# A change to a kernel

A Trainium2 kernel in Tile for eight cores. Each change is traced through the code before it is run; then its result is given, and at the end why.

## The inputs

From the reference program:

~~~python
kernel_name = 'mk_seq_postln_d1_jaxref_r8_716fc8'
~~~

The reference program's inputs, by name, type and shape, before any split over the cores:

~~~text
L0_attn_x: bfloat16 [32, 256, 128]
L0_attn_W_q: bfloat16 [128, 64]
L0_attn_W_k: bfloat16 [128, 64]
L0_attn_W_v: bfloat16 [128, 64]
L0_attn_W_o: bfloat16 [64, 128]
L0_ffn_in_proj_w: bfloat16 [384, 128]
L0_ffn_in_proj_b: bfloat16 [384]
L0_ffn_out_proj_w: bfloat16 [128, 128]
L0_ffn_out_proj_b: bfloat16 [128]
L0_ffn_gate_w: bfloat16 [8, 128]
L0_ffn_gate_b: bfloat16 [8]
L0_ffn_expert_w: bfloat16 [8, 128, 128]
L0_ffn_expert_b: bfloat16 [8, 128]
L0_ffn_ln1_w: bfloat16 [128]
L0_ffn_ln1_b: bfloat16 [128]
L0_ffn_ln2_w: bfloat16 [128]
L0_ffn_ln2_b: bfloat16 [128]
~~~

## The kernel

This version passes the check below.

~~~python
import numpy as np
import ml_dtypes
from contextlib import ExitStack
from concourse import bass, mybir
BF = mybir.dt.bfloat16
FP = mybir.dt.float32
A = mybir.AluOpType
F = mybir.ActivationFunctionType
AX = mybir.AxisListType
S = 4
def input_shard_spec():
    return {"L0_attn_x": (("core_a", "core_b", "hbm"), None, None)}
def _tables():
    ident = np.eye(128, dtype=np.float32)
    i = np.arange(128)
    tri = (i[:, None] <= i[None, :]).astype(np.float32)
    tri384 = np.concatenate([tri, np.ones((128, 128), np.float32), tri], 1)
    ntri = np.where(i[:, None] <= i[None, :], 0.0, -1e30).astype(np.float32)
    inv = 1.0 / 10000.0 ** (np.arange(0, 8, 2, dtype=np.float32) / 8)
    ang = np.arange(256, dtype=np.float32)[None, :] * inv[(i % 8) // 2][:, None].astype(np.float32)
    kmask = np.zeros((128, 8), np.float32)
    kmask[i, (i % 64) // 8] = 1.0
    tie = np.zeros((128, 8), np.float32)
    tie[1] = -np.arange(8) * 2.0 ** -16
    sel01 = np.zeros((128, 128), np.float32)
    sel01[0:2] = 1.0
    cen = ident - 1.0 / 128
    parts = [("ident", ident), ("cen", cen), ("kmask", kmask), ("tie", tie), ("sel01", sel01), ("tri", tri384), ("ntri", ntri), ("cos", np.cos(ang)), ("sin", np.sin(ang))]
    off, n = {}, 0
    for k, v in parts:
        off[k] = (n, n + v.shape[1])
        n += v.shape[1]
    return np.concatenate([v for _, v in parts], 1).astype(ml_dtypes.bfloat16), off
def kernel(tc, ins, outs):
    nc = tc.nc
    out = outs[0]
    x = ins["L0_attn_x"]
    tab_np, off = _tables()
    tab_d = nc.inline_tensor(tab_np, name="tables")
    V, SC, PE, PO = nc.vector, nc.scalar, nc.tensor, nc.gpsimd
    with ExitStack() as es:
        cp = es.enter_context(tc.sbuf_pool(name="consts", bufs=1))
        wp = es.enter_context(tc.sbuf_pool(name="work", bufs=2))
        sp = es.enter_context(tc.sbuf_pool(name="small", bufs=6))
        psc = es.enter_context(tc.psum_pool(name="psc", bufs=3))
        ppv = es.enter_context(tc.psum_pool(name="ppv", bufs=1))
        pmm = es.enter_context(tc.psum_pool(name="pmm", bufs=4))
        tab = cp.tile([128, tab_np.shape[1]], BF, name="tab")
        xt = [cp.tile([128, 2, 128], BF, name=f"x{s}") for s in range(S)]
        wl = cp.tile([128, 3, 64], BF, name="wl")
        woz = cp.tile([128, 128], BF, name="woz")
        rows = cp.tile([128, 128], BF, name="rows")
        gb = cp.tile([128, 8], BF, name="gb")
        inw = cp.tile([128, 3, 128], BF, name="inw")
        ow = cp.tile([128, 128], BF, name="ow")
        ew = cp.tile([128, 8, 128], BF, name="ew")
        ones = cp.tile([128, 256], BF, name="ones")
        PO.memset(rows[:], 0.0)
        V.memset(ones[:], 1.0)
        V.memset(woz[64:128, :], 0.0)
        def row1(n):
            return ins["L0_ffn_" + n].rearrange("(a d) -> a d", a=1)
        i0 = off["tri"][0]
        nc.sync.dma_start(out=xt[0][:], in_=x[0].rearrange("(t p) d -> p t d", p=128))
        nc.scalar.dma_start(out=tab[:, 0:i0], in_=tab_d[:, 0:i0])
        nc.sync.dma_start(out=wl[:, 0, :], in_=ins["L0_attn_W_k"][:, :])
        nc.sync.dma_start(out=wl[:, 1, :], in_=ins["L0_attn_W_q"][:, :])
        nc.sync.dma_start(out=wl[:, 2, :], in_=ins["L0_attn_W_v"][:, :])
        nc.sync.dma_start(out=woz[0:64, :], in_=ins["L0_attn_W_o"][:, :])
        nc.scalar.dma_start(out=tab[:, i0:], in_=tab_d[:, i0:])
        nc.sync.dma_start(out=inw[:], in_=ins["L0_ffn_in_proj_w"].rearrange("(c o) i -> o c i", o=128))
        PO.dma_start(out=rows[8:11, :], in_=ins["L0_ffn_in_proj_b"].rearrange("(a d) -> a d", a=3))
        nc.sync.dma_start(out=xt[1][:], in_=x[1].rearrange("(t p) d -> p t d", p=128))
        PO.dma_start(out=rows[0:8, :], in_=ins["L0_ffn_expert_b"][:, :])
        for r, n in ((11, "out_proj_b"), (12, "ln1_w"), (13, "ln1_b"), (14, "ln2_w"), (15, "ln2_b")):
            PO.dma_start(out=rows[r : r + 1, :], in_=row1(n))
        PO.dma_start(out=rows[16:24, :], in_=ins["L0_ffn_gate_w"][:, :])
        nc.sync.dma_start(out=ow[:], in_=ins["L0_ffn_out_proj_w"][:, :])
        nc.sync.dma_start(out=ew[:], in_=ins["L0_ffn_expert_w"].rearrange("e f d -> f e d"))
        for s in range(2, S):
            nc.sync.dma_start(out=xt[s][:], in_=x[s].rearrange("(t p) d -> p t d", p=128))
        def tb(k):
            return tab[:, off[k][0] : off[k][1]]
        ident, cen, tri, cosT, sinT, sel01, ntri = tb("ident"), tb("cen"), tb("tri"), tb("cos"), tb("sin"), tb("sel01"), tb("ntri")
        V.tensor_copy(gb[:], tb("tie"))
        nc.sync.dma_start(out=gb[0:1, :], in_=ins["L0_ffn_gate_b"].rearrange("(a d) -> a d", a=1))
        kmask = cp.tile([128, 8], FP, name="kmask")
        V.tensor_copy(kmask[:], tb("kmask"))
        neghalf = cp.tile([128, 4], FP, name="neghalf")
        PO.memset(neghalf[:], -0.5)
        NB = 3
        qz = [cp.tile([128, 256], BF, name=f"qz{i}") for i in range(NB)]
        vz = [cp.tile([128, 256], BF, name=f"vz{i}") for i in range(NB)]
        q2 = [cp.tile([128, 2, 256], BF, name=f"q2{i}") for i in range(NB)]
        kM = [cp.tile([128, 8, 256], BF, name=f"kM{i}") for i in range(NB)]
        vaug = [cp.tile([128, 2, 16, 9], BF, name=f"vaug{i}") for i in range(NB)]
        NP = 4
        Pb = [cp.tile([128, 2, 4, 256], BF, name=f"P{i}") for i in range(NP)]
        gtp = [cp.tile([128, 2, 128], BF, name=f"gtp{i}") for i in range(NB)]
        def clear(i):
            V.memset(qz[i][64:128, :], 0.0)
            V.memset(vz[i][64:128, :], 0.0)
        def clear2(i):
            V.memset(q2[i][0:64, 1, :], 0.0)
            V.memset(q2[i][64:128, 0, :], 0.0)
            V.memset(vaug[i][:], 1.0)
        clear(0)
        zero = cp.tile([128, 2048], BF, name="zero")
        PO.memset(zero[:].bitcast(FP), 0.0)
        kds = [None] * S
        for i in range(1, S):
            kds[i] = tc.dram_tile([128, 2048], BF, name=f"kd{i}")[:]
        def clear_dram():
            for i in range(1, S):
                nc.sync.dma_start(out=kds[i], in_=zero[:])
        def sel(r):
            return ident[:, r : r + 1].to_broadcast([128, 128])
        wT = cp.tile([128, 5, 128], BF, name="wT")
        weT = cp.tile([128, 8, 128], BF, name="weT")
        owT = cp.tile([128, 128], BF, name="owT")
        cols = cp.tile([128, 24], FP, name="cols")
        gateT = cp.tile([128, 8], BF, name="gateT")
        w2b = cp.tile([128, 128], BF, name="w2b")
        crow = cp.tile([128, 128], BF, name="crow")
        rowsT = cp.tile([128, 128], BF, name="rowsT")
        rowsc = cp.tile([128, 128], BF, name="rowsc")
        inr = cp.tile([128, 2, 64, 2], BF, name="inr")
        def prep0():
            clear2(0)
            for i in range(NP):
                V.memset(Pb[i][:, 1, :, 0:128].bitcast(FP), 0.0)
            yield
            clear(1)
            V.memset(crow[:], 0.0)
            clear2(1)
            yield
            clear(2)
            clear2(2)
            yield
            for i in range(NB):
                V.memset(gtp[i][:].bitcast(FP), 0.0)
            yield
        def prep1():
            wsrc = inw[:, 0:2, :].rearrange("p c (i two) -> p c i two", two=2)
            PO.tensor_copy(inr[:, :, :, 0], wsrc[:, :, :, 1])
            V.tensor_scalar(inr[:, :, :, 1], wsrc[:, :, :, 0], -1.0, None, A.mult)
            p = pmm.tile([128, 5, 128], BF, name="mm")
            for c in range(3):
                PE.transpose(p[:, c, :], inw[:, c, :], ident)
            for c in range(2):
                PE.transpose(p[:, 3 + c, :], inr[:, c].rearrange("p i two -> p (i two)"), ident)
            SC.copy(wT[:], p[:])
            yield
            p = pmm.tile([128, 128], BF, name="mm")
            PE.transpose(p[:], rows[:], ident)
            V.tensor_copy(cols[:], p[:, 0:24])
            V.tensor_copy(rowsT[:], p[:])
            yield
        def prep2():
            V.tensor_copy(gateT[:], rowsT[:, 16:24])
            p = pmm.tile([128, 2, 128], FP, name="mm")
            PE.matmul(p[:, 0, :], ow[:], cen, start=True, stop=True)
            PE.matmul(p[:, 1, :], rowsT[:], cen, start=True, stop=True)
            SC.copy(owT[:], p[:, 0, :])
            SC.copy(rowsc[:], p[:, 1, :])
            yield
            p = pmm.tile([128, 2, 128], FP, name="mm")
            PE.matmul(p[:, 0, :], sel(14), rows[:], start=True, stop=True)
            PE.matmul(p[:, 1, :], rowsT[:, 10:11].to_broadcast([128, 128]), owT[:], start=True, stop=False)
            PE.matmul(p[:, 1, :], sel(11), rowsc[:], start=False, stop=True)
            V.tensor_copy(w2b[:], p[:, 0, :])
            V.tensor_copy(crow[0:1, :], p[0:1, 1, :])
            yield
            for h in range(2):
                p = pmm.tile([128, 4, 128], FP, name="mm")
                for e in range(4):
                    PE.matmul(p[:, e, :], ew[:, 4 * h + e, :], cen, start=True, stop=True)
                SC.copy(weT[:, 4 * h : 4 * h + 4, :], p[:])
                yield
        def rstd(mv):
            ve = sp.tile([128, 2], FP, name="ve")
            V.tensor_scalar(ve[:], mv[:, :, 1], 1e-5, None, A.add)
            r = sp.tile([128, 2], FP, name="r")
            PO.tensor_tensor(r[:], ve[:], neghalf[:, 0:2], A.pow)
            return r
        def stats(src):
            mv = sp.tile([128, 2, 2], FP, name="mv")
            for t in range(2):
                st = sp.tile([128, 6], FP, name="st")
                V.bn_stats(st[:], src[:, t, :])
                V.bn_aggr(mv[:, t, :], st[:])
            return mv
        def bubble(n):
            for _ in range(2 * n):
                yield
        allout = [cp.tile([128, 2, 128], BF, name=f"allout{s}") for s in range(S)]
        every = [cp.tile([128, 8, 256], BF, name=f"every{s}") for s in range(S)]
        x0Ts = [None] * S
        scale = float(1.0 / np.sqrt(8.0))
        def stage_a(s):
            b = s % NB
            p = pmm.tile([128, 256], BF, name="mm")
            for t in range(2):
                PE.transpose(p[:, t * 128 : t * 128 + 128], xt[s][:, t, :], ident)
            yield
            xT = wp.tile([128, 256], BF, name="xT")
            V.tensor_copy(xT[:], p[:])
            yield
            pkq = pmm.tile([128, 256], FP, name="mm")
            PE.matmul(pkq[:], wl[:, 0:2, :].rearrange("p a d -> p (a d)"), xT[:], start=True, stop=False)
            PE.matmul(pkq[:], sel(0), ones[:], start=False, stop=True)
            pv = pmm.tile([128, 256], FP, name="mm")
            PE.matmul(pv[:], wl[:, 1:3, :].rearrange("p a d -> p (a d)"), xT[:], start=True, stop=True)
            yield
            ekq = wp.tile([128, 256], BF, name="ekq")
            SC.activation(ekq[:], pkq[:], F.Exp, bias=-1.0)
            SC.copy(vz[b][0:64, :], pv[64:128, :])
            kq = wp.tile([128, 256], BF, name="kq")
            V.scalar_tensor_tensor(kq[:], ekq[:], 1.0, pkq[:], A.min, A.max)
            V.tensor_copy(qz[b][0:64, :], kq[64:128, :])
            yield
            pas = []
            for src in (kq, vz[b]):
                pa = pmm.tile([128, 384], FP, name="mm")
                PE.matmul(pa[:, 0:256], src[:, 0:128], qz[b][:], start=True, stop=True)
                PE.matmul(pa[:, 256:384], src[:, 128:256], qz[b][:, 128:256], start=True, stop=True)
                pas.append(pa)
            pw = pmm.tile([128, 2, 128], FP, name="mm")
            for t in range(2):
                PE.matmul(pw[:, t, :], kq[:, t * 128 : t * 128 + 128], woz[:], start=True, stop=True)
            yield
            pt = wp.tile([128, 3, 128], BF, name="pt")
            SC.copy(pt[:].rearrange("p a b -> p (a b)"), pas[0][:])
            PO.affine_select(pt[:, 0:3:2, :], pt[:, 0:3:2, :], [[0, 2], [1, 128]], A.is_ge, 0.0, base=0, channel_multiplier=-1)
            at = wp.tile([128, 3, 128], BF, name="at")
            V.tensor_tensor(at[:].rearrange("p a b -> p (a b)"), pas[1][:], tri, A.mult)
            kwo = wp.tile([128, 2, 128], BF, name="kwo")
            SC.copy(kwo[:], pw[:])
            yield
            pn = pmm.tile([128, 2, 132], FP, name="mm")
            PE.matmul(pn[:, 0, 0:128], at[:, 0, :], kwo[:, 0, :], start=True, stop=True)
            PE.matmul(pn[:, 1, 0:128], at[:, 1, :], kwo[:, 0, :], start=True, stop=False)
            PE.matmul(pn[:, 1, 0:128], at[:, 2, :], kwo[:, 1, :], start=False, stop=True)
            PE.matmul(pn[:, 0, 128:129], pt[:, 0, :], ones[:, 0:1], start=True, stop=True)
            PE.matmul(pn[:, 1, 128:129], pt[:, 1, :], ones[:, 0:1], start=True, stop=False)
            PE.matmul(pn[:, 1, 128:129], pt[:, 2, :], ones[:, 0:1], start=False, stop=True)
            yield
            rd = sp.tile([128, 2], FP, name="rd")
            V.tensor_scalar(rd[:], pn[:, :, 128], 1e-6, None, A.max)
            V.reciprocal(rd[:], rd[:])
            y = wp.tile([128, 2, 128], FP, name="y")
            for t in range(2):
                V.scalar_tensor_tensor(y[:, t, :], pn[:, t, 0:128], rd[:, t : t + 1], xt[s][:, t, :], A.mult, A.add)
            mv = stats(y)
            r = rstd(mv)
            yield from bubble(3)
            x0 = wp.tile([128, 2, 128], BF, name="x0")
            for t in range(2):
                V.tensor_scalar(x0[:, t, :], y[:, t, :], mv[:, t, 0:1], r[:, t : t + 1], A.subtract, A.mult)
            yield
            p = pmm.tile([128, 256], BF, name="mm")
            for t in range(2):
                PE.transpose(p[:, t * 128 : t * 128 + 128], x0[:, t, :], ident)
            yield
            x0T = wp.tile([128, 256], BF, name="x0T", bufs=4)
            V.tensor_copy(x0T[:], p[:])
            x0Ts[s] = x0T
            xc = wp.tile([128, 256], BF, name="xc")
            xs = wp.tile([128, 256], BF, name="xs")
            V.tensor_tensor(xc[:], x0T[:], cosT, A.mult)
            V.tensor_tensor(xs[:], x0T[:], sinT, A.mult)
            yield
            pk = pmm.tile([128, 256], FP, name="mm")
            PE.matmul(pk[:], wT[:, 1, :], xc[:], start=True, stop=False)
            PE.matmul(pk[:], wT[:, 4, :], xs[:], start=False, stop=True)
            pq = pmm.tile([128, 256], FP, name="mm")
            PE.matmul(pq[:], wT[:, 0, :], xc[:], start=True, stop=False)
            PE.matmul(pq[:], wT[:, 3, :], xs[:], start=False, stop=True)
            yield
            kT = wp.tile([128, 256], BF, name="kT")
            SC.activation(kT[:], pk[:], F.Identity, bias=cols[:, 9:10])
            for j in range(8):
                if s == 0:
                    V.tensor_scalar(kM[b][:, j, :], kT[:], kmask[:, j : j + 1], None, A.mult)
            if s > 0:
                kd = kds[s]
                for a in range(2):
                    d = bass.AP(kd.tensor, kd.offset + a * 64 * 2048, [[8 * 2048 + 256, 8], [2048, 8], [1, 256]])
                    nc.sync.dma_start(out=d, in_=kT[64 * a : 64 * a + 64, :])
                nc.sync.dma_start(out=kM[b][:].rearrange("p j f -> p (j f)"), in_=kd)
            SC.activation(q2[b][0:64, 0, :], pq[0:64, :], F.Identity, bias=cols[0:64, 8:9])
            SC.activation(q2[b][64:128, 1, :], pq[64:128, :], F.Identity, bias=cols[64:128, 8:9])
            yield
            pv = pmm.tile([128, 2, 128], FP, name="mm")
            for t in range(2):
                PE.matmul(pv[:, t, :], x0T[:, t * 128 : t * 128 + 128], wT[:, 2, :], start=True, stop=True)
            yield
            SC.copy(vaug[b][:, :, :, 0:8], pv[:].rearrange("p t (h d) -> p t h d", h=16))
            yield
        ctxs = [None] * S
        def heads_of(j):
            return [(2 * j, 0), (2 * j + 1, 0), (2 * j, 1), (2 * j + 1, 1)]
        def stream_b():
            tiles = [(s, j, k) for s in range(S) for j in range(4) for k in range(3)]
            live = {}
            pcs = {}
            def scores(i):
                s, j, k = tiles[i]
                b = s % NB
                heads = heads_of(j)
                if k < 2:
                    sc = psc.tile([128, 2, 256], FP, name="sc")
                    for n in range(2):
                        blk, half = heads[2 * k + n]
                        PE.matmul(sc[:, n, :], kM[b][:, blk, 0:128], q2[b][:, half, :], start=(n == 0), stop=False)
                    PE.matmul(sc[:, :, 0:128], ident, ntri.unsqueeze(1).to_broadcast([128, 2, 128]), start=False, stop=True)
                else:
                    sc = psc.tile([128, 4, 128], FP, name="sc")
                    for n in range(4):
                        blk, half = heads[n]
                        PE.matmul(sc[:, n, :], kM[b][:, blk, 128:256], q2[b][:, half, 128:256], start=(n == 0), stop=False)
                    PE.matmul(sc[:], ident, ntri.unsqueeze(1).to_broadcast([128, 4, 128]), start=False, stop=True)
                live[i] = sc
            def pv(s, j):
                P = Pb[(4 * s + j) % NP]
                va = vaug[s % NB]
                if j == 0:
                    pcs[s] = ppv.tile([128, 2, 16, 9], FP, name="pc")
                pc = pcs[s]
                Pu = P[:].rearrange("p k h (m u) -> p k h u m", u=2)
                for i, (blk, half) in enumerate(heads_of(j)):
                    h = 8 * half + blk
                    for u in range(2):
                        PE.matmul(pc[:, u, h, :], Pu[:, 0, i, u, :], va[:, 0, h, :], start=True, stop=False)
                        PE.matmul(pc[:, u, h, :], Pu[:, 1, i, u, :], va[:, 1, h, :], start=False, stop=True)
                if j == 3:
                    rl = sp.tile([128, 2, 16], FP, name="rl")
                    V.reciprocal(rl[:], pc[:, :, :, 8])
                    ctx = wp.tile([128, 2, 16, 8], BF, name="ctx")
                    V.tensor_tensor(ctx[:], pc[:, :, :, 0:8], rl[:].unsqueeze(3).to_broadcast([128, 2, 16, 8]), A.mult)
                    ctxs[s] = ctx
            AHEAD = 2
            for i in range(AHEAD):
                scores(i)
            for i, (s, j, k) in enumerate(tiles):
                if i + AHEAD < len(tiles):
                    scores(i + AHEAD)
                P = Pb[(4 * s + j) % NP]
                sc = live.pop(i)
                if k < 2:
                    SC.activation(P[:, 0, 2 * k : 2 * k + 2, :], sc[:], F.Exp, scale=scale)
                else:
                    SC.activation(P[:, 1, :, 128:256], sc[:], F.Exp, scale=scale)
                if k == PVK and (s, j) != (0, 0):
                    q = 4 * s + j - 1
                    pv(q // 4, q % 4)
                yield
            yield
            pv(S - 1, 3)
            yield
        PVK = 1
        def stage_c(s):
            b = s % NB
            x0T, ctx = x0Ts[s], ctxs[s]
            x0u = x0T[:].rearrange("p (m u) -> p u m", u=2)
            p = pmm.tile([128, 256], BF, name="mm")
            for t in range(2):
                PE.transpose(p[:, t * 128 : t * 128 + 128], ctx[:, t].rearrange("p h d -> p (h d)"), ident)
            yield
            cT = wp.tile([128, 256], BF, name="cT")
            V.tensor_copy(cT[:], p[:])
            yield
            pu = pmm.tile([128, 2, 128], FP, name="mm")
            for t in range(2):
                PE.matmul(pu[:, t, :], x0u[:, t, :], cen, start=True, stop=False)
                PE.matmul(pu[:, t, :], sel(0), crow[:], start=False, stop=False)
                PE.matmul(pu[:, t, :], cT[:, t * 128 : t * 128 + 128], owT[:], start=False, stop=True)
            yield
            mv = stats(pu)
            r = rstd(mv)
            yield from bubble(2)
            xh = wp.tile([128, 2, 128], BF, name="xh")
            V.tensor_tensor(xh[:], pu[:], r[:].unsqueeze(2).to_broadcast([128, 2, 128]), A.mult)
            yield
            p = pmm.tile([128, 256], BF, name="mm")
            for t in range(2):
                PE.transpose(p[:, t * 128 : t * 128 + 128], xh[:, t, :], ident)
            yield
            x1T = wp.tile([128, 256], BF, name="x1T")
            V.tensor_scalar(x1T[:], p[:], cols[:, 12:13], cols[:, 13:14], A.mult, A.add)
            yield
            pg = pmm.tile([128, 2, 8], FP, name="mm")
            for t in range(2):
                PE.matmul(pg[:, t, :], x1T[:, t * 128 : t * 128 + 128], gateT[:], start=True, stop=False)
                PE.matmul(pg[:, t, :], sel01, gb[:], start=False, stop=True)
            yield
            m8 = sp.tile([128, 2, 8], FP, name="m8")
            for t in range(2):
                V.max(m8[:, t, :], pg[:, t, :])
            dl = sp.tile([128, 2, 8], FP, name="dl")
            V.tensor_tensor(dl[:], pg[:], m8[:, :, 0:1].to_broadcast([128, 2, 8]), A.subtract)
            ms = sp.tile([128, 2, 8], FP, name="ms")
            V.tensor_tensor(ms[:], pg[:], m8[:, :, 1:2].to_broadcast([128, 2, 8]), A.is_ge)
            for _ in range(2):
                yield
            eg = sp.tile([128, 2, 8], FP, name="eg")
            SC.activation(eg[:], dl[:], F.Exp)
            yield from bubble(1)
            sg = sp.tile([128, 2], FP, name="sg")
            V.tensor_reduce(sg[:], eg[:], AX.X, A.add)
            V.reciprocal(sg[:], sg[:])
            V.tensor_tensor(ms[:], ms[:], eg[:], A.mult)
            gt = gtp[b]
            V.tensor_tensor(gt[:, :, 0:8], ms[:], sg[:].unsqueeze(2).to_broadcast([128, 2, 8]), A.mult)
            yield
            p = pmm.tile([128, 256], BF, name="mm")
            for t in range(2):
                PE.transpose(p[:, t * 128 : t * 128 + 128], gt[:, t, :], ident)
            xg = wp.tile([128, 8, 256], BF, name="xg")
            for e in range(0, 8, 4):
                pb = pmm.tile([128, 4, 256], BF, name="mm")
                for i in range(4):
                    for t in range(2):
                        PE.transpose(pb[:, i, t * 128 : t * 128 + 128], gt[:, t, e + i : e + i + 1].to_broadcast([128, 128]), ident)
                yield
                if e == 0:
                    gT = wp.tile([128, 256], BF, name="gT")
                    SC.copy(gT[:], p[:])
                V.tensor_tensor(xg[:, e : e + 4, :], pb[:], x1T[:].unsqueeze(1).to_broadcast([128, 4, 256]), A.mult)
                yield
            po = pmm.tile([128, 2, 128], FP, name="mm")
            for t in range(2):
                sl = slice(t * 128, t * 128 + 128)
                PE.matmul(po[:, t, :], x1T[:, sl], cen, start=True, stop=False)
                PE.matmul(po[:, t, :], gT[:, sl], rowsc[:], start=False, stop=False)
                for e in range(8):
                    PE.matmul(po[:, t, :], xg[:, e, sl], weT[:, e, :], start=False, stop=(e == 7))
            yield
            mv = stats(po)
            r = rstd(mv)
            yield
            yield
            yield
            px = pmm.tile([128, 2, 128], FP, name="mm")
            for t in range(2):
                PE.matmul(px[:, t, :], x0u[:, t, :], ident, start=True, stop=False)
                PE.matmul(px[:, t, :], sel(15), rows[:], start=False, stop=True)
            yield
            z = wp.tile([128, 2, 128], FP, name="z")
            z2 = wp.tile([128, 2, 128], FP, name="z2")
            for t in range(2):
                V.scalar_tensor_tensor(z[:, t, :], po[:, t, :], r[:, t : t + 1], w2b[:], A.mult, A.mult)
            V.tensor_tensor(z2[:], z[:], px[:], A.add)
            mv = stats(z2)
            r = rstd(mv)
            if s < S - 1:
                nm = sp.tile([128, 2], FP, name="nm")
                V.tensor_scalar(nm[:], mv[:, :, 0], -1.0, None, A.mult)
                for t in range(2):
                    PO.tensor_scalar(allout[s][:, t, :], z2[:, t, :], nm[:, t : t + 1], r[:, t : t + 1], A.add, A.mult)
            else:
                yield from bubble(1)
                for t in range(2):
                    V.tensor_scalar(allout[s][:, t, :], z2[:, t, :], mv[:, t, 0:1], r[:, t : t + 1], A.subtract, A.mult)
            send(s)
            yield
        o_v = out.rearrange("(r s) (m u) f -> s m r (u f)", s=S, u=2)
        def send(s):
            with tc.collective(replica_groups=[list(range(8))], shared_outs=[every[s][:]], sems=1) as cc:
                (recv,) = cc.sems
                cc.remote_dma_broadcast_einops(every[s][:], allout[s][:].rearrange("p t f -> p (t f)"), remote_sem=recv, repeat="R p f -> S p R f")
                cc.wait_inc(recv, 16, acquire=[every[s][:]])
            nc.sync.dma_start(out=o_v[s], in_=every[s][:])
        class Chain:
            def __init__(self, gen):
                self.gen, self.n, self.done = gen, 0, False
            def run(self, phase):
                if not self.done and self.n % 2 == phase:
                    self.n += 1
                    try:
                        next(self.gen)
                    except StopIteration:
                        self.done = True
        def drain(*chains):
            while not all(c.done for c in chains):
                for phase in (0, 1):
                    for c in chains:
                        c.run(phase)
        drain(Chain(stage_a(0)), Chain(prep0()), Chain(prep1()))
        clear_dram()
        a1 = Chain(stage_a(1))
        for _ in range(6):
            a1.run(0)
            a1.run(1)
        with tc.manual_schedule(engines={mybir.EngineType.PE, mybir.EngineType.Activation, mybir.EngineType.DVE, mybir.EngineType.Pool}):
            bs = stream_b()
            chains = [a1, Chain(prep2())]
            begin = {2: 2, 12: 3}
            tick, c_next, more = 0, 0, True
            while more or chains or c_next < S:
                if tick in begin:
                    chains.insert(0, Chain(stage_a(begin[tick])))
                while c_next < S and ctxs[c_next] is not None:
                    chains.append(Chain(stage_c(c_next)))
                    c_next += 1
                chains = [c for c in chains if not c.done]
                if more:
                    more = next(bs, 0) is None
                for phase in (0, 1):
                    for c in chains:
                        c.run(phase)
                tick += 1
~~~

## The check

Each version is built for the chip and then run in the instruction-level simulator with its race detector on. The run must end, and the outputs must be finite and agree with the reference within bounds. A version can fail by a data race, a semaphore race, a deadlock, NaN or inf, wrong values, a read of memory that it has not written, or a refusal by the build. The simulator fills memory that was never written with NaN and refuses most reads of bytes that still belong to an earlier tile. Tile gives a tile its slot at its first write; tiles of one tag take their slots in the order in which the code first writes them, while other ready work may be reordered; a deadlock over slots is found when the kernel is built. The race detector takes semaphore waits and drains, with what follows from them, as order. Queue order serves between TensorE's matmuls and transposes, except in the row-tile case below; on another engine it does not order a compute instruction's write after an earlier compute instruction's read, whatever the distance. It also counts as data races, when nothing orders them, two engines on one PSUM bank and 32-partition quadrant, reads included; two matmuls from different row tiles of one tiling mode into one bank and quadrant; and two Pool instructions in which different Q7 cores both read or both write the same 16 partitions, the cores being counted from each operand's start partition. A wait on an engine's compute instruction covers its earlier compute instructions. Most reads of SBUF or PSUM bytes last written under another tensor's name are refused, padding included.

## Change 1, to the kernel above

~~~diff
--- before.py
+++ after.py
@@ -15,7 +15,6 @@
     i = np.arange(128)
     tri = (i[:, None] <= i[None, :]).astype(np.float32)
     tri384 = np.concatenate([tri, np.ones((128, 128), np.float32), tri], 1)
-    ntri = np.where(i[:, None] <= i[None, :], 0.0, -1e30).astype(np.float32)
     inv = 1.0 / 10000.0 ** (np.arange(0, 8, 2, dtype=np.float32) / 8)
     ang = np.arange(256, dtype=np.float32)[None, :] * inv[(i % 8) // 2][:, None].astype(np.float32)
     kmask = np.zeros((128, 8), np.float32)
@@ -25,7 +24,7 @@
     sel01 = np.zeros((128, 128), np.float32)
     sel01[0:2] = 1.0
     cen = ident - 1.0 / 128
-    parts = [("ident", ident), ("cen", cen), ("kmask", kmask), ("tie", tie), ("sel01", sel01), ("tri", tri384), ("ntri", ntri), ("cos", np.cos(ang)), ("sin", np.sin(ang))]
+    parts = [("ident", ident), ("cen", cen), ("kmask", kmask), ("tie", tie), ("sel01", sel01), ("tri", tri384), ("cos", np.cos(ang)), ("sin", np.sin(ang))]
     off, n = {}, 0
     for k, v in parts:
         off[k] = (n, n + v.shape[1])
@@ -81,7 +80,7 @@
             nc.sync.dma_start(out=xt[s][:], in_=x[s].rearrange("(t p) d -> p t d", p=128))
         def tb(k):
             return tab[:, off[k][0] : off[k][1]]
-        ident, cen, tri, cosT, sinT, sel01, ntri = tb("ident"), tb("cen"), tb("tri"), tb("cos"), tb("sin"), tb("sel01"), tb("ntri")
+        ident, cen, tri, cosT, sinT, sel01 = tb("ident"), tb("cen"), tb("tri"), tb("cos"), tb("sin"), tb("sel01")
         V.tensor_copy(gb[:], tb("tie"))
         nc.sync.dma_start(out=gb[0:1, :], in_=ins["L0_ffn_gate_b"].rearrange("(a d) -> a d", a=1))
         kmask = cp.tile([128, 8], FP, name="kmask")
@@ -107,12 +106,9 @@
         clear(0)
         zero = cp.tile([128, 2048], BF, name="zero")
         PO.memset(zero[:].bitcast(FP), 0.0)
-        kds = [None] * S
-        for i in range(1, S):
-            kds[i] = tc.dram_tile([128, 2048], BF, name=f"kd{i}")[:]
+        kd = tc.dram_tile([128, 2048], BF, name="kd")[:]
         def clear_dram():
-            for i in range(1, S):
-                nc.sync.dma_start(out=kds[i], in_=zero[:])
+            nc.sync.dma_start(out=kd, in_=zero[:])
         def sel(r):
             return ident[:, r : r + 1].to_broadcast([128, 128])
         wT = cp.tile([128, 5, 128], BF, name="wT")
@@ -283,7 +279,6 @@
                 if s == 0:
                     V.tensor_scalar(kM[b][:, j, :], kT[:], kmask[:, j : j + 1], None, A.mult)
             if s > 0:
-                kd = kds[s]
                 for a in range(2):
                     d = bass.AP(kd.tensor, kd.offset + a * 64 * 2048, [[8 * 2048 + 256, 8], [2048, 8], [1, 256]])
                     nc.sync.dma_start(out=d, in_=kT[64 * a : 64 * a + 64, :])
@@ -310,16 +305,16 @@
                 heads = heads_of(j)
                 if k < 2:
                     sc = psc.tile([128, 2, 256], FP, name="sc")
+                    PE.matmul(sc[:], ident, kM[b][:, 0:2, :], start=True, stop=True)
                     for n in range(2):
                         blk, half = heads[2 * k + n]
-                        PE.matmul(sc[:, n, :], kM[b][:, blk, 0:128], q2[b][:, half, :], start=(n == 0), stop=False)
-                    PE.matmul(sc[:, :, 0:128], ident, ntri.unsqueeze(1).to_broadcast([128, 2, 128]), start=False, stop=True)
+                        PE.matmul(sc[:, n, :], kM[b][:, blk, 0:128], q2[b][:, half, :], start=True, stop=True)
                 else:
                     sc = psc.tile([128, 4, 128], FP, name="sc")
+                    PE.matmul(sc[:], ident, kM[b][:, 0:2, :].rearrange("p a (c f) -> p (a c) f", c=2), start=True, stop=True)
                     for n in range(4):
                         blk, half = heads[n]
-                        PE.matmul(sc[:, n, :], kM[b][:, blk, 128:256], q2[b][:, half, 128:256], start=(n == 0), stop=False)
-                    PE.matmul(sc[:], ident, ntri.unsqueeze(1).to_broadcast([128, 4, 128]), start=False, stop=True)
+                        PE.matmul(sc[:, n, :], kM[b][:, blk, 128:256], q2[b][:, half, 128:256], start=True, stop=True)
                 live[i] = sc
             def pv(s, j):
                 P = Pb[(4 * s + j) % NP]
@@ -351,6 +346,11 @@
                     SC.activation(P[:, 0, 2 * k : 2 * k + 2, :], sc[:], F.Exp, scale=scale)
                 else:
                     SC.activation(P[:, 1, :, 128:256], sc[:], F.Exp, scale=scale)
+                if k == 2:
+                    pa = P[:]
+                    pitch = pa.ap[0][0]
+                    dg = bass.AP(pa.tensor, pa.offset, [[pitch, 128], [1024 + 128, 2], [256, 4], [1, 128]])
+                    PO.affine_select(dg, dg, [[0, 2], [0, 4], [1, 128]], A.is_ge, 0.0, base=0, channel_multiplier=-1)
                 if k == PVK and (s, j) != (0, 0):
                     q = 4 * s + j - 1
                     pv(q // 4, q % 4)
@@ -486,27 +486,28 @@
                 for phase in (0, 1):
                     for c in chains:
                         c.run(phase)
-        drain(Chain(stage_a(0)), Chain(prep0()), Chain(prep1()))
+        def offset(chain, n):
+            def gen():
+                yield from bubble(n)
+                yield from chain
+            return Chain(gen())
         clear_dram()
-        a1 = Chain(stage_a(1))
-        for _ in range(6):
-            a1.run(0)
-            a1.run(1)
-        with tc.manual_schedule(engines={mybir.EngineType.PE, mybir.EngineType.Activation, mybir.EngineType.DVE, mybir.EngineType.Pool}):
+        drain(Chain(stage_a(0)), Chain(prep0()), offset(prep1(), 2), offset(stage_a(1), 4), offset(stage_a(2), 8))
+        eng = mybir.EngineType
+        with tc.manual_schedule(engines={eng.PE, eng.Activation, eng.DVE, eng.Pool}):
             bs = stream_b()
-            chains = [a1, Chain(prep2())]
-            begin = {2: 2, 12: 3}
+            chains = [Chain(prep2()), offset(stage_a(3), 2)]
             tick, c_next, more = 0, 0, True
             while more or chains or c_next < S:
-                if tick in begin:
-                    chains.insert(0, Chain(stage_a(begin[tick])))
+                if more:
+                    more = next(bs, 0) is None
                 while c_next < S and ctxs[c_next] is not None:
                     chains.append(Chain(stage_c(c_next)))
                     c_next += 1
                 chains = [c for c in chains if not c.done]
-                if more:
-                    more = next(bs, 0) is None
                 for phase in (0, 1):
+                    if more and tick % 2 != phase:
+                        continue
                     for c in chains:
                         c.run(phase)
                 tick += 1
~~~

### Trace

1. Hunks in order.
- `ntri` leaves the table, `parts` and the unpacking; `tab` is 128 columns narrower.
- `kds[1..3]` become one DRAM tile `kd`, cleared once; `kd = kds[s]` goes.
- `scores`: a full-bank matmul of `ident` with `kM[b][:, 0:2, :]` comes first. The head matmuls become `start=True, stop=True` and the mask matmul goes.
- After the k == 2 Exp, a Pool `affine_select` runs in place on a hand-built AP over `Pb`.
- Driver: `clear_dram()` comes first; stage_a(0..2) and prep0/prep1 are drained with offsets; stage_a(3) and prep2 run beside the stream. The stream steps first in a tick, and chains take one phase per tick while `more`.

2. Table. Does a use of `ntri` remain? Both uses were in `scores`, and both are removed. `i0 = off["tri"][0]` is unaffected by a part after `tri`, and `tab[:, i0:]` still covers tri, cos and sin. Closed.

3. Shared `kd`. The pattern `[[8*2048+256, 8], [2048, 8], [1, 256]]` with offset a*64*2048 puts row 64a+8i+j at columns 256i..256i+255. These positions are the same for s = 1, 2, 3, so s = 2 overwrites exactly what s = 1 wrote and the rest stays zero from `out=kd, in_=zero[:]`. Values hold. Order: s = 2's write must follow s = 1's read `in_=kd`. The Trainium skill's DMA page says two DMAs on one queue are not ordered, so a semaphore wait is needed. All accesses name the tile's tensor, and Tile tracks write-after-read on it as it does the clear, write and read chain. `kT` has two slots, and each new one waits for its readers. `zero` is written by Pool before the clear. In `stage_a`, `kd` is now only read, so the closure name resolves.

4. The new first matmul in `scores`. k < 2: output [128, 2, 256] fp32 is 2048 bytes, one bank; the moving operand is 512 columns. k == 2: `"p a (c f) -> p (a c) f"` has steps 256 and 128 with c = 2, merging to step 128, count 4. Does its junk survive? k < 2 heads write n = 0 (columns 0..255) and n = 1 (256..511); k == 2 writes four blocks of 128. Every column is overwritten. The skill's PSUM page says `first_mm` clears bits, not data, over the bank and overwrites its own output; n = 1's start therefore leaves n = 0's data. Nothing accumulates, so cleared bits do no harm. All writers are TensorE with full-array operands, hence queue order serves. kM blocks 0 and 1 are written for s = 0 by `V.tensor_scalar`, otherwise by the load.

5. The mask. P is [2, 4, 256], so k steps 1024 and head 256. `dg` reaches offset 0 + 256h + q and 1152 + 256h + q, highest 1152 + 768 + 127 = 2047, inside the row. The first half is P[:, 0, h, 0:128], the second P[:, 1, h, 128:256]: both diagonal blocks. The condition q - p >= 0 keeps keys not after the query, as `ntri` did; otherwise 0.0. Unmasked exponents are of ordinary score size and are replaced, not multiplied. P[:, 1, :, 0:128] stays zero from prep0. Partition plus three free dims is four, which the ISA layout holds; operands are SBUF bf16, legal for Pool. Partition step is `pa.ap[0][0]`, one row.

6. Is the mask before its reader? For (0,0): Exps at i = 0, 1, 2, select at i = 2, `pv(0, 0)` at i = 4. Middle (1,3): i = 23 then pv at 25. Last (3,3): select at i = 47, pv at the 49th following step. The Exp writes precede the select and the PE reads follow it in code; Tile adds the waits. `Pb` comes round after four j; its Exp waits for pv, which waited for the select. All Pool operands here start at partition 0, so each core keeps its own 16 partitions.

7. Early stage_a(3): does it overwrite slot b = 0 before the code reads s = 0? Bubble(2) is four yields and a chain takes one step per tick, so segment k is at tick 4 + k. Segments: 0 transpose, 2 pkq, 4 pas, 6 pn, 7 stats, five empty ones (8 to 12), 13 x0, 14 transpose, 15 x0T, 16 pk/pq, 17 kT/kM/q2, 18 pv, 19 vaug. kM[0] and q2[0] are written at tick 21; the last s = 0 scores, tile 11, are issued at tick 9. vaug[0] is written at tick 23; `pv(0, 3)` is at tick 13. First s = 3 scores: tile 36 at tick 34. The order is right on both sides.

8. Drain. stage_a(1) starts at step 8 and stage_a(2) at 16. prep0 has done `clear(1)`, `clear2(1)`, `clear(2)`, `clear2(2)` by step 2. prep1 runs at steps 4 and 5; `wT` and `cols` are needed at steps 16 and 17. Both in time.

9. Slots of tag "mm", four. Drain: step 4 has pas, pas, pw plus prep1's p, exactly four, and p's reader is in the same segment; step 16 has 2 + 1; step 18 has 1 + 2; step 20 has 3. Manual part: stage_a(3) holds 3 at tick 8, prep2 being finished. stage_c(0) starts at 14, (1) at 26, (2) at 38, (3) at 50. `pu` lives over segments 2 to 7, `po` over 20 to 25. Tick 20: 2 + pu0 = 3. Tick 30: 2 + pu1 = 3. Tick 38: po0 + px0 + one = 3. Tick 42: 2 + pu2 = 3. Tick 50: po1 + px1 + one = 3. Tick 52: 2 + pu3 = 3. Never five.

10. Other slots. `psc` has three: scores(i+2) is issued before Exp i, and scores(i+3) after, so three live. `ppv`: the next `pc` comes after ctx is computed. `x0T` has four buffers for four s. `y` lives over segments 7 to 13 with starts 8 apart, and `x1T` over 9 to 20 with starts 12 apart; two slots suffice. Ctx is read one tick after being made at 13, 25 and 37.

11. Circular waits on fixed-order engines. Every dependency points backward in code order, and slots are free in code order, so no cycle forms. The added selects sit behind `pow` and, at tick 39, `send(0)`. Each core issues its own broadcast before its wait for the arrivals, so that wait does not hold the broadcast back.

12. Termination: `more` goes false at tick 50, chains then take both phases, and a chain with odd n takes phase 1. `c_next` reaches 4.

13. Weighing: no fault is found. The riskiest access is the shared `kd`, rewritten for s = 2 and 3; it is closed by identical block positions and by tracked accesses to one tile. Next is the hand-built `dg`, whose tracking on an SBUF tile is not shown by other code. The forecast is a pass.

Verdict before the run: it passes the check (chance of passing: 82 in 100).

### Result

The version passed the check.

## Why change 1 passed

A near version produced NaN or inf:

~~~text
concourse.bass_interp.WorkerFailure: Worker process crashed during simulation: 1 (exit code 1), 2 (exit code 1), 3 (exit code 1), 4 (exit code 1), 5 (exit code 1), 6 (exit code 1), 7 (exit code 1), 8 (exit code 1)
Worker 1 raised bass_rust.NonfiniteError: kd_183 has 229376 nan elements, 87.5%
(The other workers' errors are in this exception's `raised`, and on stderr.)
~~~

From that version to this one:

~~~diff
--- before.py
+++ after.py
@@ -306,4 +306,5 @@
                 if k < 2:
                     sc = psc.tile([128, 2, 256], FP, name="sc")
+                    PE.matmul(sc[:], ident, kM[b][:, 0:2, :], start=True, stop=True)
                     for n in range(2):
                         blk, half = heads[2 * k + n]
@@ -311,4 +312,5 @@
                 else:
                     sc = psc.tile([128, 4, 128], FP, name="sc")
+                    PE.matmul(sc[:], ident, kM[b][:, 0:2, :].rearrange("p a (c f) -> p (a c) f", c=2), start=True, stop=True)
                     for n in range(4):
                         blk, half = heads[n]
@@ -490,6 +492,6 @@
                 yield from chain
             return Chain(gen())
+        clear_dram()
         drain(Chain(stage_a(0)), Chain(prep0()), offset(prep1(), 2), offset(stage_a(1), 4), offset(stage_a(2), 8))
-        clear_dram()
         eng = mybir.EngineType
         with tc.manual_schedule(engines={eng.PE, eng.Activation, eng.DVE, eng.Pool}):
~~~

The place most easily broken is the single `kd`. Each `stage_a(s)` with s > 0 writes only part of it: the pattern `[[8 * 2048 + 256, 8], [2048, 8], [1, 256]]`, run for two values of `a`, covers 2 x 8 x 8 x 256 = 32768 of 128 x 2048 = 262144 elements. The load `in_=kd` then reads all of it, so the other 229376 elements must already be zero.

`clear_dram()` before `drain(...)` keeps this right, because that drain now contains stage_a(1) and stage_a(2). The near version called it after the drain. Its message gives 229376 NaN elements, 87.5 %, which is 262144 minus one stage's blocks. The failing access is likely the first load of `kd` in stage_a(1); the message names only the tensor. The deciding rule is the check's NaN fill of unwritten memory, together with code order: Tile honours dependencies in the order written and cannot move a later clear ahead of an earlier read.

Sharing one buffer is sound because every s writes the same block positions, so one clear serves all three. In the kernel before the change, the drain held no stage with s > 0, so `clear_dram()` after it still preceded stage_a(1). The two full-bank matmuls also differ between the versions; the NaN count is explained without them.

On a chip. No chip run of this version is shown, and a pass in the simulator leaves that open.

The trace in hindsight. The forecast was right. Step 3 decided it: identical positions for s = 1, 2, 3, and zeros elsewhere from `out=kd, in_=zero[:]`. It took the clear's place before the first load from step 1 and never tested it against the stages now inside the drain, which is where the near version broke.

One false count, in step 6: "pv at the 49th following step". The select is at i = 47 and `pv(S - 1, 3)` runs at tick 49, the second step after it.

The other counts hold on recount: 2047, the stage_a and stage_c segments, and the "mm" totals. The pass settles in the simulator the doubt over the hand-built `dg` and over rewriting `kd` for s = 2 and 3.

To carry over. When a change moves work into an earlier drain, or merges buffers that are only partly rewritten, check that the one-time clear still comes in code order before the first full read, and that every user writes the same positions.
